# Four-layer graph network stack in raw Bass: five engine programs, software-pipelined over 128 graphs in five chains, with hand-written semaphores

A Trainium2 kernel in raw Bass, reviewed for correctness before it was run.

## The reference

~~~python
import numpy as np
import jax
import jax.numpy as jnp
def _softmax(x, axis=-1):
    return jax.nn.softmax(x, axis=axis)
def _gelu(x):
    return jax.nn.gelu(x, approximate=True)
def _silu(x):
    return jax.nn.silu(x)
def _sigmoid(x):
    return jax.nn.sigmoid(x)
def _layernorm(x, axis=-1, eps=1e-05):
    m = jnp.mean(x, axis=axis, keepdims=True)
    v = jnp.var(x, axis=axis, keepdims=True)
    return (x - m) / jnp.sqrt(v + eps)
def _scatter_add(tgt, idx, src, axis=0):
    return tgt.at[idx].add(src)
def _segment_sum(src, seg, n):
    return jax.ops.segment_sum(src, seg, n)
kernel_name = 'mk_adj_preln_d4_adj_r2_3e9f16'
def setup_inputs(seed: int=0):
    np.random.seed(seed)
    _w = jnp.asarray
    def _rec_inputs():
        import jax
        import jax.numpy as jnp
        _gk = jax.random.key(seed)
        x = 7.22e-05 + 1 * jax.random.normal(jax.random.fold_in(_gk, 1), (128, 128, 256), jnp.float32)
        _a = jax.random.bernoulli(jax.random.fold_in(_gk, 2), 0.03125, (128, 128))
        _a = jnp.logical_or(_a, jnp.swapaxes(_a, -1, -2))
        _a = jnp.logical_or(_a, jnp.eye(128, dtype=bool))
        adj = _a.astype(jnp.int32)
        return (x, adj)
    x, adj = _rec_inputs()
    def _L0_gnn_setup():
        import jax, jax.numpy as jnp
        import numpy as np
        LEAKY_ALPHA = 0.01
        NEG_INF = -1000000000.0
        LN_EPS = 1e-05
        def _gat_heads(x, adj, W, a):
            O = W.shape[-1]
            Wh = jnp.einsum('bnf,hfo->bhno', x, W)
            f1 = jnp.einsum('bhno,ho->bhn', Wh, a[:, :O])
            f2 = jnp.einsum('bhno,ho->bhn', Wh, a[:, O:])
            e = f1[:, :, :, None] + f2[:, :, None, :]
            e = jnp.where(e > 0, e, LEAKY_ALPHA * e)
            e = jnp.where(adj[None, None] > 0, e, NEG_INF)
            attn = jax.nn.softmax(e, axis=-1)
            return jnp.einsum('bhnm,bhmo->bhno', attn, Wh)
        key = jax.random.key(seed)
        ks = jax.random.split(key, 10)
        B, N, F_in, F_hid, H, F_out, D_ff = (8, 1024, 256, 256, 4, 256, 256)
        s = 0.05
        return {'enc_inputs': jax.random.normal(ks[0], (B, N, F_in), jnp.float32), 'adj': jax.random.randint(ks[1], (N, N), 0, 2, jnp.int32), 'W_heads': jax.random.normal(ks[2], (H, F_in, F_hid), jnp.float32) * s, 'a_heads': jax.random.normal(ks[3], (H, 2 * F_hid), jnp.float32) * s, 'W_out': jax.random.normal(ks[4], (H * F_hid, F_out), jnp.float32) * s, 'a_out': jax.random.normal(ks[5], (2 * F_out,), jnp.float32) * s, 'w1': jax.random.normal(ks[6], (F_out, D_ff), jnp.float32) * s, 'b1': jnp.zeros((D_ff,), jnp.float32), 'w2': jax.random.normal(ks[7], (D_ff, F_out), jnp.float32) * s, 'b2': jnp.zeros((F_out,), jnp.float32), 'ln_gamma': jnp.ones((F_out,), jnp.float32), 'ln_beta': jnp.zeros((F_out,), jnp.float32)}
    _L0_gnn_all = _L0_gnn_setup()
    _L0_gnn_in = {k: v for k, v in _L0_gnn_all.items() if k in ('W_heads', 'a_heads', 'W_out', 'a_out', 'w1', 'b1', 'w2', 'b2', 'ln_gamma', 'ln_beta')}
    del _L0_gnn_all
    def _L1_gnn_setup():
        import jax, jax.numpy as jnp
        import numpy as np
        D_MODEL = 256
        NUM_HEADS = 8
        D_HEAD = D_MODEL // NUM_HEADS
        B, N = (4, 1024)
        key = jax.random.key(seed)
        ks = jax.random.split(key, 10)
        s = 1.0 / np.sqrt(D_MODEL)
        inp = {'h': jax.random.normal(ks[0], (B, N, D_MODEL), dtype=jnp.float32), 'adj': jax.random.randint(ks[1], (N, N), 0, 2, dtype=jnp.int32), 'Wq': jax.random.uniform(ks[2], (D_MODEL, D_MODEL), jnp.float32, -s, s), 'bq': jax.random.uniform(ks[3], (D_MODEL,), jnp.float32, -s, s), 'Wk': jax.random.uniform(ks[4], (D_MODEL, D_MODEL), jnp.float32, -s, s), 'bk': jax.random.uniform(ks[5], (D_MODEL,), jnp.float32, -s, s), 'Wv': jax.random.uniform(ks[6], (D_MODEL, D_MODEL), jnp.float32, -s, s), 'bv': jax.random.uniform(ks[7], (D_MODEL,), jnp.float32, -s, s), 'Wo': jax.random.uniform(ks[8], (D_MODEL, D_MODEL), jnp.float32, -s, s), 'bo': jax.random.uniform(ks[9], (D_MODEL,), jnp.float32, -s, s)}
        return inp
    _L1_gnn_all = _L1_gnn_setup()
    _L1_gnn_in = {k: v for k, v in _L1_gnn_all.items() if k in ('Wq', 'bq', 'Wk', 'bk', 'Wv', 'bv', 'Wo', 'bo')}
    del _L1_gnn_all
    def _L2_gnn_setup():
        import jax, jax.numpy as jnp
        import numpy as np
        B, K, DIN, DOUT = (32, 64, 256, 256)
        key = jax.random.key(seed)
        k1, k2, k3, k4 = jax.random.split(key, 4)
        x = jax.random.normal(k1, (B, K, DIN), dtype=jnp.float32)
        adj = jax.random.randint(k2, (K, K), 0, 2, dtype=jnp.int32)
        W = jax.random.normal(k3, (DOUT, 2 * DIN), dtype=jnp.float32) * 0.02
        b = jax.random.normal(k4, (DOUT,), dtype=jnp.float32) * 0.02
        return {'x': x, 'adj': adj, 'W': W, 'b': b}
    _L2_gnn_all = _L2_gnn_setup()
    _L2_gnn_in = {k: v for k, v in _L2_gnn_all.items() if k in ('W', 'b')}
    del _L2_gnn_all
    def _L3_gnn_setup():
        import jax, jax.numpy as jnp
        import numpy as np
        B, N, F, F1 = (512, 75, 256, 128)
        NEG = -1000000000.0
        ALPHA = 0.2
        key = jax.random.key(seed)
        k1, k2, k3, k4 = jax.random.split(key, 4)
        X = jax.random.normal(k1, (B, N, F), dtype=jnp.float32)
        A = jax.random.randint(k2, (N, N), 0, 2, dtype=jnp.int32)
        W = jax.random.normal(k3, (F, F1), dtype=jnp.float32) * (1.0 / np.sqrt(F))
        a = jax.random.normal(k4, (2, F1, 1), dtype=jnp.float32) * (1.0 / np.sqrt(F1))
        return {'X': X, 'A': A, 'W': W, 'a': a}
    _L3_gnn_all = _L3_gnn_setup()
    _L3_gnn_in = {k: v for k, v in _L3_gnn_all.items() if k in ('W', 'a')}
    del _L3_gnn_all
    return {'x': x, 'adj': adj, 'L0_gnn_W_heads': _L0_gnn_in['W_heads'], 'L0_gnn_a_heads': _L0_gnn_in['a_heads'], 'L0_gnn_W_out': _L0_gnn_in['W_out'], 'L0_gnn_a_out': _L0_gnn_in['a_out'], 'L0_gnn_w1': _L0_gnn_in['w1'], 'L0_gnn_b1': _L0_gnn_in['b1'], 'L0_gnn_w2': _L0_gnn_in['w2'], 'L0_gnn_b2': _L0_gnn_in['b2'], 'L0_gnn_ln_gamma': _L0_gnn_in['ln_gamma'], 'L0_gnn_ln_beta': _L0_gnn_in['ln_beta'], 'L1_gnn_Wq': _L1_gnn_in['Wq'], 'L1_gnn_bq': _L1_gnn_in['bq'], 'L1_gnn_Wk': _L1_gnn_in['Wk'], 'L1_gnn_bk': _L1_gnn_in['bk'], 'L1_gnn_Wv': _L1_gnn_in['Wv'], 'L1_gnn_bv': _L1_gnn_in['bv'], 'L1_gnn_Wo': _L1_gnn_in['Wo'], 'L1_gnn_bo': _L1_gnn_in['bo'], 'L2_gnn_W': _L2_gnn_in['W'], 'L2_gnn_b': _L2_gnn_in['b'], 'L3_gnn_W': _L3_gnn_in['W'], 'L3_gnn_a': _L3_gnn_in['a']}
def reference(x, adj, L0_gnn_W_heads, L0_gnn_a_heads, L0_gnn_W_out, L0_gnn_a_out, L0_gnn_w1, L0_gnn_b1, L0_gnn_w2, L0_gnn_b2, L0_gnn_ln_gamma, L0_gnn_ln_beta, L1_gnn_Wq, L1_gnn_bq, L1_gnn_Wk, L1_gnn_bk, L1_gnn_Wv, L1_gnn_bv, L1_gnn_Wo, L1_gnn_bo, L2_gnn_W, L2_gnn_b, L3_gnn_W, L3_gnn_a):
    import jax
    import jax.numpy as jnp
    def _L0_gnn_ref(enc_inputs, adj, W_heads, a_heads, W_out, a_out, w1, b1, w2, b2, ln_gamma, ln_beta):
        import jax, jax.numpy as jnp
        import numpy as np
        LEAKY_ALPHA = 0.01
        NEG_INF = -1000000000.0
        LN_EPS = 1e-05
        def _gat_heads(x, adj, W, a):
            O = W.shape[-1]
            Wh = jnp.einsum('bnf,hfo->bhno', x, W)
            f1 = jnp.einsum('bhno,ho->bhn', Wh, a[:, :O])
            f2 = jnp.einsum('bhno,ho->bhn', Wh, a[:, O:])
            e = f1[:, :, :, None] + f2[:, :, None, :]
            e = jnp.where(e > 0, e, LEAKY_ALPHA * e)
            e = jnp.where(adj[None, None] > 0, e, NEG_INF)
            attn = jax.nn.softmax(e, axis=-1)
            return jnp.einsum('bhnm,bhmo->bhno', attn, Wh)
        B, N, _ = enc_inputs.shape
        h = jax.nn.elu(_gat_heads(enc_inputs, adj, W_heads, a_heads))
        h = jnp.transpose(h, (0, 2, 1, 3)).reshape(B, N, -1)
        out = _gat_heads(h, adj, W_out[None], a_out[None])[:, 0]
        out = jax.nn.elu(out)
        ffn = jnp.maximum(out @ w1 + b1, 0.0) @ w2 + b2
        y = ffn + out
        mu = jnp.mean(y, axis=-1, keepdims=True)
        var = jnp.var(y, axis=-1, keepdims=True)
        return (y - mu) / jnp.sqrt(var + LN_EPS) * ln_gamma + ln_beta
    def _L1_gnn_ref(h, adj, Wq, bq, Wk, bk, Wv, bv, Wo, bo):
        import jax, jax.numpy as jnp
        import numpy as np
        D_MODEL = 256
        NUM_HEADS = 8
        D_HEAD = D_MODEL // NUM_HEADS
        B, N = (4, 1024)
        b, n, _ = h.shape
        def split_heads(x):
            return x.reshape(b, n, NUM_HEADS, D_HEAD).transpose(0, 2, 1, 3)
        q = split_heads(h @ Wq.T + bq)
        k = split_heads(h @ Wk.T + bk)
        v = split_heads(h @ Wv.T + bv)
        scale = 1.0 / np.sqrt(D_HEAD)
        scores = jnp.einsum('bhqd,bhkd->bhqk', q, k) * scale
        mask = (adj == 0)[None, None, :, :]
        scores = jnp.where(mask, -jnp.inf, scores)
        attn = jax.nn.softmax(scores, axis=-1)
        out = jnp.einsum('bhqk,bhkd->bhqd', attn, v)
        out = out.transpose(0, 2, 1, 3).reshape(b, n, D_MODEL)
        return out @ Wo.T + bo
    def _L2_gnn_ref(x, adj, W, b):
        import jax, jax.numpy as jnp
        import numpy as np
        B, K, DIN, DOUT = (32, 64, 256, 256)
        Din = x.shape[-1]
        Wi, Wj = (W[:, :Din], W[:, Din:])
        mi = jnp.einsum('bkd,od->bko', x, Wi)
        mj = jnp.einsum('bkd,od->bko', x, Wj)
        a = adj.astype(x.dtype)
        deg = a.sum(axis=1)
        out = deg[None, :, None] * (mi + b) + jnp.einsum('ij,bjo->bio', a, mj)
        return out
    def _L3_gnn_ref(X, A, W, a):
        import jax, jax.numpy as jnp
        import numpy as np
        B, N, F, F1 = (512, 75, 256, 128)
        NEG = -1000000000.0
        ALPHA = 0.2
        h = jnp.einsum('bnf,fo->bno', X, W)
        att_self = jnp.einsum('bno,od->bnd', h, a[0])
        att_neigh = jnp.einsum('bno,od->bnd', h, a[1])
        e = att_self + jnp.swapaxes(att_neigh, 1, 2)
        e = jax.nn.leaky_relu(e, ALPHA)
        adj = A.astype(h.dtype)
        e = e + NEG * (1.0 - adj)[None, :, :]
        alpha = jax.nn.softmax(e, axis=-1)
        out = jnp.einsum('bij,bjo->bio', alpha, h)
        return jnp.concatenate([out, h], axis=-1)
    h = jnp.maximum(_layernorm(x, axis=-1), 0.0)
    x = x + _L0_gnn_ref(h, adj, L0_gnn_W_heads, L0_gnn_a_heads, L0_gnn_W_out, L0_gnn_a_out, L0_gnn_w1, L0_gnn_b1, L0_gnn_w2, L0_gnn_b2, L0_gnn_ln_gamma, L0_gnn_ln_beta)
    h = jnp.maximum(_layernorm(x, axis=-1), 0.0)
    x = x + _L1_gnn_ref(h, adj, L1_gnn_Wq, L1_gnn_bq, L1_gnn_Wk, L1_gnn_bk, L1_gnn_Wv, L1_gnn_bv, L1_gnn_Wo, L1_gnn_bo)
    h = jnp.maximum(_layernorm(x, axis=-1), 0.0)
    x = x + _L2_gnn_ref(h, adj, L2_gnn_W, L2_gnn_b)
    h = jnp.maximum(_layernorm(x, axis=-1), 0.0)
    x = x + _L3_gnn_ref(h, adj, L3_gnn_W, L3_gnn_a)
    return x
_drawn_inputs = setup_inputs
def setup_inputs(seed=0):
    import zlib
    import numpy as np
    out = dict(_drawn_inputs(seed))
    spreads = {'L0_gnn_b1': (0.0, 0.1),
     'L0_gnn_b2': (0.0, 0.1),
     'L0_gnn_ln_gamma': (1.0, 0.2),
     'L0_gnn_ln_beta': (0.0, 0.1)}
    factors = {'L0_gnn_a_out': 3.944,
     'L1_gnn_Wq': 8.0,
     'L1_gnn_bq': 42.668,
     'L1_gnn_Wk': 8.0,
     'L1_gnn_bk': 64.0,
     'L1_gnn_bv': 4.41,
     'L3_gnn_a': 8.0}
    for name, (base, spread) in spreads.items():
        noise = np.random.default_rng([zlib.crc32(name.encode()), seed]).standard_normal(out[name].shape)
        drawn = base * np.exp(spread * noise) if base else spread * noise
        out[name] = jnp.asarray(drawn.astype(out[name].dtype))
    for name, factor in factors.items():
        out[name] = (out[name] * factor).astype(out[name].dtype)
    return out
~~~

## The kernel

A first version; none has passed the check yet.

The kernel runs all four pre-norm residual graph layers for 128 graphs while each graph stays in one of eight SBUF slots. The work is cut into chains A to E, with A working on graph i, B on i-1 and so on. Every engine walks a fixed order of steps per round, with an unrolled prologue and epilogue around a `Fori` loop. Each step has its own semaphore counting graphs, and PSUM is split by chain into 2+2+1+2+1 banks. Attention masks are added on TensorE as `-1e11`, the score vectors `W·a` are computed once in setup, and load, store and slot reuse run on the sync queue.

~~~python
import concourse.bass as bass
from concourse import mybir
from contextlib import ExitStack
ALU = mybir.AluOpType
ACT = mybir.ActivationFunctionType
AX = mybir.AxisListType
F32 = mybir.dt.float32
BF16 = mybir.dt.bfloat16
I32 = mybir.dt.int32
EPS = 1e-5
MASKED = -1e11
SLOPE_L0 = 0.01
SLOPE_L3 = 0.2
HEADS_L1 = 8
SLOTS = 8
CHAINS = "ABCDE"
PE_ORDER = """
B_o D_zT C_fT D_qkv A_zT E_zT C_s A_wh D_s E_m A_fT C_pT B_hT C_o E_am A_s C_hT E_zT3 D_pT B_wh E_h C_hid E_fT
D_o E_s C_ffn D_oT A_pT D_out E_pT E_o
""".split()
ACT_ORDER = """
D_hT B_exp A_hT D_qc E_hT C_slope C_exp A_whc_hi A_whc_lo C_attn D_exp C_oexp B_hTc_lo A_slope E_hT3 C_hTc
D_pTc_lo A_exp B_whc E_hc C_hidc E_slope D_oTc E_exp A_attn E_attn
""".split()
DVE_ORDER = """
D_stats A_stats D_z E_stats A_z C_fTc E_z B_h D_kc D_vc C_max A_fcopy C_recip D_max E_mj A_fTc B_hTc_hi E_x3
C_h E_z3 A_max D_pTc_hi A_norm E_fTc D_on E_max C_y E_recip C_x1 D_x2 E_left
""".split()
POOL_ORDER = """
C_xb D_rstd A_rstd D_xb E_rstd E_rstd3 C_hb E_right C_rstd
""".split()
STEP_SEMAPHORES = """
A_stats A_moments A_var A_rstd A_z A_zT A_hT A_f A_fcopy A_wh_hi A_wh_lo A_whc_hi A_whc_lo A_fT A_fTc A_s A_slope A_leaky
A_max A_shift A_exp A_sum A_recip A_norm A_pT A_attn
B_o B_exp B_min B_h B_hT B_hTc_lo B_hTc_hi B_wh B_whc
C_fT C_fTc C_s C_slope C_leaky C_max C_exp C_recip C_pT C_attn C_o C_oexp C_min C_h C_hb C_hT C_hTc C_hid C_hidc C_ffn C_y
C_stats C_moments C_var C_rstd C_xb C_g C_x1
D_stats D_moments D_var D_rstd D_z D_xb D_zT D_hT D_q D_kv D_qc D_kc D_vc D_s D_max D_shift D_exp D_pT D_pTc_lo D_pTc_hi
D_o D_recip D_on D_oT D_oTc D_out D_x2
E_stats E_moments E_var E_rstd E_z E_zT E_hT E_m E_mj E_xm E_am E_x3
E_stats3 E_moments3 E_var3 E_rstd3 E_z3 E_zT3 E_hT3 E_h E_hc E_fT E_fTc E_s E_slope E_leaky E_max E_exp E_recip E_pT E_attn
E_o E_left E_right
""".split()
def gnn_stack(nc, x, adj, w_heads, a_heads, w_out, a_out, w1, b1, w2, b2, gamma, beta,
              wqT, bq, wkT, bk, wvT, bv, woT, bo, wijT, b_l2, w_l3, a_l3, out):
    GRAPHS, N, D = x.shape
    P = 128
    assert N == P and D == 2 * P
    K = D // P
    H0 = w_heads.shape[0]
    HD = H0 * D
    KH = HD // P
    DH = D // HEADS_L1
    HPC = P // DH
    F3 = w_l3.shape[1]
    SCALE = float(DH) ** -0.5
    with ExitStack() as ctx:
        def sb(name, shape, dt=F32):
            return ctx.enter_context(nc.sbuf_tensor(name, shape, dt))
        def ps(name, shape):
            return ctx.enter_context(nc.psum_tensor(name, shape, F32))
        def sem(name):
            return ctx.enter_context(nc.semaphore(name))
        ident = sb("ident", [P, P])
        ident_bf = sb("ident_bf", [P, P], BF16)
        rows = sb("rows", [2 * H0, 2 * H0, P])
        head_of = sb("head_of", [P, HPC])
        adj_i = sb("adj_i", [P, P], I32)
        adj_f = sb("adj_f", [P, P])
        adjT = sb("adjT", [P, P])
        mask = sb("mask", [P, P], BF16)
        deg = sb("deg", [P, 1])
        minus_half = sb("minus_half", [P, 1])
        wh_w = sb("wh_w", [P, K, H0, D])
        wa_w = sb("wa_w", [P, K, 2 * H0])
        a0_b = sb("a0_b", [P, H0, 2 * D])
        wout_w = sb("wout_w", [P, KH, D + 2])
        aout_b = sb("aout_b", [P, 2 * D])
        w1_w = sb("w1_w", [P, K, D])
        w2_w = sb("w2_w", [P, K, D])
        b1_c = sb("b1_c", [P, K])
        b2_b = sb("b2_b", [P, D])
        gamma_b = sb("gamma_b", [P, D])
        beta_b = sb("beta_b", [P, D])
        wq_w = sb("wq_w", [P, K, D])
        wk_w = sb("wk_w", [P, K, D])
        wv_w = sb("wv_w", [P, K, D])
        wo_w = sb("wo_w", [P, K, D])
        bq_c = sb("bq_c", [P, K])
        bk_c = sb("bk_c", [P, K])
        bv_b = sb("bv_b", [P, D])
        bo_b = sb("bo_b", [P, D])
        wij_w = sb("wij_w", [P, K, 2 * D])
        bl2_b = sb("bl2_b", [P, D])
        w3_w = sb("w3_w", [P, K, F3 + 2])
        a3_b = sb("a3_b", [P, 2 * F3])
        products = sb("products", [P, D])
        xs = sb("xs", [P, SLOTS, D])
        A_st, A_mv, A_ve, A_rs = sb("A_st", [P, 6]), sb("A_mv", [P, 2]), sb("A_ve", [P, 1]), sb("A_rs", [P, 1])
        A_z, A_hT = sb("A_z_t", [P, D]), sb("A_hT_t", [P, D])
        A_f, A_fT = sb("A_f_t", [P, 2 * H0]), sb("A_fT_t", [2 * H0, P])
        A_l = sb("A_l", [P, H0, P])
        A_m, A_sum, A_rec = sb("A_m", [P, H0]), sb("A_sum_t", [P, H0]), sb("A_rec", [P, H0])
        whs = sb("whs", [P, H0, D])
        attnT = sb("attnT", [P, H0, P])
        B_e = sb("B_e", [P, HD])
        B_hT = sb("B_hT_t", [P, KH, P])
        wh2 = sb("wh2", [P, D + 2])
        C_fT = sb("C_fT_t", [2, P])
        C_l, C_aT = sb("C_l", [P, P]), sb("C_aT", [P, P])
        C_m, C_sum, C_rec = sb("C_m", [P, 1]), sb("C_sum", [P, 1]), sb("C_rec", [P, 1])
        C_e, C_h, C_hb, C_hT, C_hid = (sb(n, [P, D]) for n in ("C_e", "C_h_t", "C_hb_t", "C_hT_t", "C_hid_t"))
        C_y, C_g = sb("C_y_t", [P, D]), sb("C_g_t", [P, D])
        C_st, C_mv, C_ve, C_rs = sb("C_st", [P, 6]), sb("C_mv", [P, 2]), sb("C_ve", [P, 1]), sb("C_rs", [P, 1])
        D_st, D_mv, D_ve, D_rs = sb("D_st", [P, 6]), sb("D_mv", [P, 2]), sb("D_ve", [P, 1]), sb("D_rs", [P, 1])
        D_z, D_hT = sb("D_z_t", [P, D]), sb("D_hT_t", [P, D])
        D_q = sb("D_q_t", [P, K, P])
        D_k = sb("D_k_t", [P, K, HPC, P])
        D_v = sb("D_v_t", [P, HEADS_L1, DH + 1])
        D_s = sb("D_s_t", [P, HEADS_L1, P])
        D_pT = sb("D_pT_t", [P, HEADS_L1, P])
        D_m, D_rec = sb("D_m", [P, HEADS_L1]), sb("D_rec", [P, HEADS_L1])
        D_o, D_oT = sb("D_o_t", [P, D]), sb("D_oT_t", [P, D])
        E_st, E_mv, E_ve, E_rs = sb("E_st", [P, 6]), sb("E_mv", [P, 2]), sb("E_ve", [P, 1]), sb("E_rs", [P, 1])
        E_z, E_hT = sb("E_z_t", [P, D]), sb("E_hT_t", [P, D])
        E_mj = sb("E_mj_t", [P, D])
        E_h = sb("E_h_t", [P, F3 + 2])
        E_fT = sb("E_fT_t", [2, P])
        E_l, E_aT = sb("E_l", [P, P]), sb("E_aT", [P, P])
        E_m, E_sum, E_rec = sb("E_m_t", [P, 1]), sb("E_sum", [P, 1]), sb("E_rec", [P, 1])
        pA = ps("pA", [P, 2, 512])
        pB = ps("pB", [P, 2, 512])
        pC = ps("pC", [P, 512])
        pD = ps("pD", [P, 2, 512])
        pE = ps("pE", [P, 512])
        S = {name: sem(name) for name in STEP_SEMAPHORES}
        weights_loaded = sem("weights_loaded")
        zeroed = sem("zeroed")
        consts_built = sem("consts_built")
        adj_ready = sem("adj_ready")
        adjT_done = sem("adjT_done")
        deg_ready = sem("deg_ready")
        dve_setup = sem("dve_setup")
        x_loaded = sem("x_loaded")
        stored = sem("stored")
        def slot(g):
            return xs[:, g % SLOTS, :]
        def done(eng, name, g):
            eng.wait_ge(S[name], g + 1)
        def done_apart(eng, name, g):
            eng.wait_ge(consts_built, 4)
            done(eng, name, g)
        def done_before(eng, name, g):
            if not (isinstance(g, int) and g == 0):
                eng.wait_ge(S[name], g)
        def rounds(eng, order, steps):
            def one(i):
                for name in order:
                    g = i - CHAINS.index(name[0])
                    if not isinstance(g, int) or 0 <= g < GRAPHS:
                        steps[name](g)
            for i in range(len(CHAINS)):
                one(i)
            with eng.Fori(len(CHAINS), GRAPHS) as i:
                one(i)
            for i in range(GRAPHS, GRAPHS + len(CHAINS) - 1):
                one(i)
        small_loads = [
            (b1_c[:, :], b1),
            (bq_c[:, :], bq),
            (bk_c[:, :], bk),
            (b2_b[:, :], b2.partition_broadcast(P)),
            (gamma_b[:, :], gamma.partition_broadcast(P)),
            (beta_b[:, :], beta.partition_broadcast(P)),
            (bv_b[:, :], bv.partition_broadcast(P)),
            (bo_b[:, :], bo.partition_broadcast(P)),
            (bl2_b[:, :], b_l2.partition_broadcast(P)),
            (aout_b[:, :], a_out.partition_broadcast(P)),
            (a3_b[:, :], a_l3.rearrange("t f one -> (t f one)").partition_broadcast(P)),
            (a0_b[:, :, :].rearrange("p h d -> p (h d)"), a_heads.rearrange("h d -> (h d)").partition_broadcast(P)),
        ]
        loads = [(adj_i[:, :], adj)]
        loads += [(wh_w[:, c, :, :], w_heads[:, c * P:(c + 1) * P, :].rearrange("h p d -> p h d")) for c in range(K)]
        loads += [(wout_w[:, :, 0:D], w_out.rearrange("(k p) d -> p k d", p=P)),
                  (w3_w[:, :, 0:F3], w_l3.rearrange("(k p) d -> p k d", p=P))]
        loads += [(t[:, :, :], w.rearrange("(k p) d -> p k d", p=P))
                  for t, w in ((w1_w, w1), (w2_w, w2), (wq_w, wqT), (wk_w, wkT), (wv_w, wvT), (wo_w, woT), (wij_w, wijT))]
        LOADED = 16 * (len(loads) + len(small_loads))
        block = ctx.enter_context(nc.Block())
        @block.sync
        def _(sp):
            for dst, src in loads:
                sp.dma_start(dst, src).then_inc(weights_loaded, 16)
            def load(g, freed):
                if freed:
                    sp.wait_ge(stored, 16 * (g - SLOTS + 1))
                if not (isinstance(g, int) and g == 0):
                    sp.wait_ge(x_loaded, 16 * g)
                sp.dma_start(slot(g), x[g]).then_inc(x_loaded, 16)
            def store(g):
                done(sp, "E_left", g)
                done(sp, "E_right", g)
                sp.dma_start(out[g], slot(g)).then_inc(stored, 16)
            for g in range(SLOTS):
                load(g, freed=False)
            with sp.Fori(0, GRAPHS - SLOTS) as g:
                store(g)
                load(g + SLOTS, freed=True)
            for g in range(GRAPHS - SLOTS, GRAPHS):
                sp.wait_ge(stored, 16 * g)
                store(g)
            sp.wait_ge(stored, 16 * GRAPHS)
        @block.gpsimd
        def _(pool):
            pool.memset(ident[:, :], 0.0).then_inc(zeroed, 1)
            pool.memset(rows[:, :, :], 0.0).then_inc(zeroed, 1)
            pool.memset(head_of[:, :], 1.0).then_inc(zeroed, 1)
            pool.memset(minus_half[:, :], -0.5).then_inc(zeroed, 1)
            pool.wait_ge(zeroed, 4)
            pool.affine_select(out=ident[:, :], in_=ident[:, :], compare_op=ALU.not_equal, fill=1.0, base=0,
                               pattern=[[-1, P]], channel_multiplier=1).then_inc(consts_built, 1)
            pool.affine_select(out=rows[:, :, :], in_=rows[:, :, :], compare_op=ALU.not_equal, fill=1.0, base=0,
                               pattern=[[-1, 2 * H0], [0, P]], channel_multiplier=1).then_inc(consts_built, 1)
            pool.affine_select(out=head_of[:, :], in_=head_of[:, :], compare_op=ALU.is_ge, fill=0.0, base=0,
                               pattern=[[-DH, HPC]], channel_multiplier=1).then_inc(consts_built, 1)
            pool.wait_ge(consts_built, 3)
            pool.affine_select(out=head_of[:, :], in_=head_of[:, :], compare_op=ALU.is_ge, fill=0.0, base=DH - 1,
                               pattern=[[DH, HPC]], channel_multiplier=-1).then_inc(consts_built, 1)
            pool.wait_ge(weights_loaded, LOADED)
            def rstd(chain, var, result, ve, rs):
                def step(g):
                    done(pool, chain + var, g)
                    pool.tensor_tensor(rs[:, :], ve[:, :], minus_half[:, :], ALU.pow).then_inc(S[chain + result], 1)
                return step
            def C_xb(g):
                done(pool, "A_z", g)
                pool.tensor_tensor(slot(g), slot(g), beta_b[:, :], ALU.add).then_inc(S["C_xb"], 1)
            def C_hb_step(g):
                done(pool, "C_h", g)
                pool.tensor_tensor(C_hb[:, :], C_h[:, :], b2_b[:, :], ALU.add).then_inc(S["C_hb"], 1)
            def D_xb(g):
                done(pool, "D_z", g)
                pool.tensor_tensor(slot(g), slot(g), bo_b[:, :], ALU.add).then_inc(S["D_xb"], 1)
            def E_right(g):
                done(pool, "E_hc", g)
                done(pool, "E_z3", g)
                right = xs[:, g % SLOTS, F3:D]
                pool.tensor_tensor(right, right, E_h[:, 0:F3], ALU.add).then_inc(S["E_right"], 1)
            rounds(pool, POOL_ORDER, {
                "A_rstd": rstd("A", "_var", "_rstd", A_ve, A_rs), "C_xb": C_xb, "C_hb": C_hb_step,
                "C_rstd": rstd("C", "_var", "_rstd", C_ve, C_rs),
                "D_rstd": rstd("D", "_var", "_rstd", D_ve, D_rs), "D_xb": D_xb,
                "E_rstd": rstd("E", "_var", "_rstd", E_ve, E_rs),
                "E_rstd3": rstd("E", "_var3", "_rstd3", E_ve, E_rs), "E_right": E_right,
            })
        @block.scalar
        def _(act):
            for dst, src in small_loads:
                act.dma_start(dst, src).then_inc(weights_loaded, 16)
            act.wait_ge(weights_loaded, LOADED)
            def relu_copy(after, signal, dst, src):
                def step(g):
                    done(act, after, g)
                    act.activation(dst, src, ACT.Relu).then_inc(S[signal], 1)
                return step
            def copy(after, signal, dst, src):
                def step(g):
                    done(act, after, g)
                    act.activation(dst, src, ACT.Copy).then_inc(S[signal], 1)
                return step
            def A_whc_hi(g):
                done(act, "A_wh_hi", g)
                done_before(act, "B_o", g)
                act.activation(whs[:, 2:4, :].rearrange("p h d -> p (h d)"), pA[:, 1, :], ACT.Copy).then_inc(S["A_whc_hi"], 1)
            def A_whc_lo(g):
                done(act, "A_wh_lo", g)
                act.activation(whs[:, 0:2, :].rearrange("p h d -> p (h d)"), pA[:, 0, :], ACT.Copy).then_inc(S["A_whc_lo"], 1)
            def A_slope(g):
                done(act, "A_s", g)
                act.activation(A_l[:, :, :].rearrange("p h m -> p (h m)"), pA[:, 0, :], ACT.Copy, scale=SLOPE_L0)\
                   .then_inc(S["A_slope"], 1)
            def A_exp(g):
                done(act, "A_shift", g)
                flat = A_l[:, :, :].rearrange("p h m -> p (h m)")
                act.activation(flat, flat, ACT.Exp).then_inc(S["A_exp"], 1)
            def A_attn(g):
                done(act, "A_pT", g)
                done_before(act, "B_o", g)
                act.activation(attnT[:, :, :].rearrange("p h m -> p (h m)"), pA[:, 1, :], ACT.Copy).then_inc(S["A_attn"], 1)
            def B_exp(g):
                done(act, "B_o", g)
                act.activation(B_e[:, :], pB[:, :, :].rearrange("p b n -> p (b n)"), ACT.Exp).then_inc(S["B_exp"], 1)
            def B_hTc_lo(g):
                done(act, "B_hT", g)
                act.activation(B_hT[:, 0:4, :].rearrange("p k n -> p (k n)"), pB[:, 0, :], ACT.Copy).then_inc(S["B_hTc_lo"], 1)
            def B_whc(g):
                done(act, "B_wh", g)
                done_before(act, "C_o", g)
                act.activation(wh2[:, :], pB[:, 0, 0:D + 2], ACT.Copy).then_inc(S["B_whc"], 1)
            def slope(chain, dst, src, alpha):
                def step(g):
                    done(act, chain + "_s", g)
                    act.activation(dst, src, ACT.Copy, scale=alpha).then_inc(S[chain + "_slope"], 1)
                return step
            def exp_and_sum(chain, t, minus_max, total):
                def step(g):
                    done(act, chain + "_max", g)
                    act.activation(t[:, :], t[:, :], ACT.Exp, bias=minus_max[:, :], accum_out=total[:, :])\
                       .then_inc(S[chain + "_exp"], 1)
                return step
            def C_oexp(g):
                done(act, "C_o", g)
                done(act, "C_recip", g)
                act.activation(C_e[:, :], pC[:, 0:D], ACT.Exp, scale=C_rec[:, :]).then_inc(S["C_oexp"], 1)
            def C_hidc(g):
                done(act, "C_hid", g)
                act.activation(C_hid[:, 0:P], pC[:, 0:P], ACT.Relu, bias=b1_c[:, 0:1])
                act.activation(C_hid[:, P:D], pC[:, P:D], ACT.Relu, bias=b1_c[:, 1:2]).then_inc(S["C_hidc"], 1)
            def D_qc(g):
                done(act, "D_q", g)
                act.activation(D_q[:, 0, :], pD[:, 0, 0:P], ACT.Identity, bias=bq_c[:, 0:1])
                act.activation(D_q[:, 1, :], pD[:, 0, P:D], ACT.Identity, bias=bq_c[:, 1:2]).then_inc(S["D_qc"], 1)
            def D_exp(g):
                done(act, "D_shift", g)
                flat = D_s[:, :, :].rearrange("p h m -> p (h m)")
                act.activation(flat, flat, ACT.Exp, scale=SCALE).then_inc(S["D_exp"], 1)
            def E_hc(g):
                done(act, "E_h", g)
                done_before(act, "E_right", g)
                act.activation(E_h[:, :], pE[:, 0:F3 + 2], ACT.Copy).then_inc(S["E_hc"], 1)
            rounds(act, ACT_ORDER, {
                "A_hT": relu_copy("A_zT", "A_hT", A_hT[:, :], pA[:, 0, 0:D]),
                "A_whc_hi": A_whc_hi, "A_whc_lo": A_whc_lo, "A_slope": A_slope, "A_exp": A_exp, "A_attn": A_attn,
                "B_exp": B_exp, "B_hTc_lo": B_hTc_lo, "B_whc": B_whc,
                "C_slope": slope("C", C_l[:, :], pC[:, 0:P], SLOPE_L0),
                "C_exp": exp_and_sum("C", C_l, C_m, C_sum),
                "C_attn": copy("C_pT", "C_attn", C_aT[:, :], pC[:, P:2 * P]),
                "C_oexp": C_oexp,
                "C_hTc": copy("C_hT", "C_hTc", C_hT[:, :], pC[:, D:2 * D]),
                "C_hidc": C_hidc,
                "D_hT": relu_copy("D_zT", "D_hT", D_hT[:, :], pD[:, 0, 0:D]),
                "D_qc": D_qc, "D_exp": D_exp,
                "D_pTc_lo": copy("D_pT", "D_pTc_lo", D_pT[:, 0:4, :].rearrange("p h n -> p (h n)"), pD[:, 0, :]),
                "D_oTc": copy("D_oT", "D_oTc", D_oT[:, :], pD[:, 1, 0:D]),
                "E_hT": relu_copy("E_zT", "E_hT", E_hT[:, :], pE[:, 0:D]),
                "E_hT3": relu_copy("E_zT3", "E_hT3", E_hT[:, :], pE[:, D:2 * D]),
                "E_hc": E_hc,
                "E_slope": slope("E", E_l[:, :], pE[:, 384:512], SLOPE_L3),
                "E_exp": exp_and_sum("E", E_l, E_m, E_sum),
                "E_attn": copy("E_pT", "E_attn", E_aT[:, :], pE[:, 256:384]),
            })
        @block.vector
        def _(dve):
            dve.wait_ge(weights_loaded, LOADED)
            dve.wait_ge(consts_built, 4)
            dve.tensor_copy(adj_f[:, :], adj_i[:, :]).then_inc(adj_ready, 1)
            dve.wait_ge(adj_ready, 1)
            dve.tensor_reduce(deg[:, :], adj_f[:, :], AX.X, ALU.add).then_inc(dve_setup, 1)
            dve.tensor_scalar(products[:, 0:P], adj_f[:, :], 0.0, -1.0, ALU.is_gt, ALU.add).then_inc(deg_ready, 1)
            dve.wait_ge(deg_ready, 1)
            dve.tensor_scalar(mask[:, :], products[:, 0:P], -MASKED, None, ALU.mult).then_inc(dve_setup, 1)
            dve.tensor_copy(ident_bf[:, :], ident[:, :]).then_inc(dve_setup, 1)
            dve.memset(D_v[:, :, :], 1.0).then_inc(dve_setup, 1)
            dve.wait_ge(dve_setup, 4)
            count = 4
            dots = [(wh_w[:, c, h, :], a0_b[:, h, t * D:(t + 1) * D], wa_w[:, c, t * H0 + h:t * H0 + h + 1])
                    for c in range(K) for h in range(H0) for t in range(2)]
            dots += [(wout_w[:, c, 0:D], aout_b[:, t * D:(t + 1) * D], wout_w[:, c, D + t:D + t + 1])
                     for c in range(KH) for t in range(2)]
            dots += [(w3_w[:, c, 0:F3], a3_b[:, t * F3:(t + 1) * F3], w3_w[:, c, F3 + t:F3 + t + 1])
                     for c in range(K) for t in range(2)]
            for w, a, dot in dots:
                dve.tensor_tensor_reduce(products[:, 0:a.shape[1]], w, a, 1.0, 0.0, ALU.mult, ALU.add, dot)\
                   .then_inc(dve_setup, 1)
                count += 1
                dve.wait_ge(dve_setup, count)
            dve.wait_ge(adjT_done, 1)
            dve.tensor_copy(adjT[:, :], pA[:, 0, 0:P]).then_inc(dve_setup, 1)
            assert count + 1 == 5 + len(dots)
            def norm_steps(eng_x, chain, suffix, st, mv, ve, after):
                def stats(g):
                    dve.wait_ge(consts_built, 4)
                    after(g)
                    dve.bn_stats(st[:, :], eng_x(g)).then_inc(S[chain + "_stats" + suffix], 1)
                    done_apart(dve, chain + "_stats" + suffix, g)
                    dve.bn_aggr(mv[:, :], st[:, :]).then_inc(S[chain + "_moments" + suffix], 1)
                    done(dve, chain + "_moments" + suffix, g)
                    dve.tensor_scalar(ve[:, :], mv[:, 1:2], EPS, None, ALU.add).then_inc(S[chain + "_var" + suffix], 1)
                return stats
            def normalise(chain, suffix, z, mv, rs):
                def step(g):
                    done(dve, chain + "_rstd" + suffix, g)
                    dve.tensor_scalar(z[:, :], slot(g), mv[:, 0:1], rs[:, 0:1], ALU.subtract, ALU.mult)\
                       .then_inc(S[chain + "_z" + suffix], 1)
                return step
            def copy(after, signal, dst, src):
                def step(g):
                    done(dve, after, g)
                    dve.tensor_copy(dst, src).then_inc(S[signal], 1)
                return step
            def A_max(g):
                done(dve, "A_slope", g)
                flat = A_l[:, :, :].rearrange("p h m -> p (h m)")
                dve.tensor_tensor(flat, pA[:, 0, :], flat, ALU.max).then_inc(S["A_leaky"], 1)
                done(dve, "A_leaky", g)
                dve.tensor_reduce(A_m[:, :], A_l[:, :, :], AX.X, ALU.max).then_inc(S["A_max"], 1)
                done(dve, "A_max", g)
                for h in range(H0):
                    last = dve.tensor_scalar(A_l[:, h, :], A_l[:, h, :], A_m[:, h:h + 1], None, ALU.subtract)
                last.then_inc(S["A_shift"], 1)
            def A_norm(g):
                done(dve, "A_exp", g)
                dve.tensor_reduce(A_sum[:, :], A_l[:, :, :], AX.X, ALU.add).then_inc(S["A_sum"], 1)
                done(dve, "A_sum", g)
                dve.reciprocal(A_rec[:, :], A_sum[:, :]).then_inc(S["A_recip"], 1)
                done(dve, "A_recip", g)
                for h in range(H0):
                    last = dve.tensor_scalar(A_l[:, h, :], A_l[:, h, :], A_rec[:, h:h + 1], None, ALU.mult)
                last.then_inc(S["A_norm"], 1)
            def B_h(g):
                done(dve, "B_exp", g)
                dve.tensor_scalar(B_e[:, :], B_e[:, :], 1.0, -1.0, ALU.min, ALU.add).then_inc(S["B_min"], 1)
                done(dve, "B_min", g)
                dve.tensor_tensor(B_e[:, :], pB[:, :, :].rearrange("p b n -> p (b n)"), B_e[:, :], ALU.max)\
                   .then_inc(S["B_h"], 1)
            def minus_max(chain, m, t, scores):
                def step(g):
                    done(dve, chain + "_slope", g)
                    dve.tensor_tensor(t[:, :], scores, t[:, :], ALU.max).then_inc(S[chain + "_leaky"], 1)
                    done(dve, chain + "_leaky", g)
                    dve.tensor_reduce(m[:, :], t[:, :], AX.X, ALU.max, negate=True).then_inc(S[chain + "_max"], 1)
                return step
            def recip(chain, r, total):
                def step(g):
                    done(dve, chain + "_exp", g)
                    dve.reciprocal(r[:, :], total[:, :]).then_inc(S[chain + "_recip"], 1)
                return step
            def C_h_step(g):
                done(dve, "C_oexp", g)
                dve.tensor_scalar(C_e[:, :], C_e[:, :], 1.0, -1.0, ALU.min, ALU.add).then_inc(S["C_min"], 1)
                done(dve, "C_min", g)
                done_before(dve, "C_hb", g)
                dve.scalar_tensor_tensor(out=C_h[:, :], in0=pC[:, 0:D], scalar=C_rec[:, :], in1=C_e[:, :],
                                         op0=ALU.mult, op1=ALU.max).then_inc(S["C_h"], 1)
            def C_y_step(g):
                done(dve, "C_ffn", g)
                done(dve, "C_hb", g)
                dve.tensor_tensor(C_y[:, :], pC[:, D:2 * D], C_hb[:, :], ALU.add).then_inc(S["C_y"], 1)
                C_stats(g)
            def C_after_y(g):
                done(dve, "C_y", g)
            C_stats = norm_steps(lambda g: C_y[:, :], "C", "", C_st, C_mv, C_ve, C_after_y)
            def C_x1(g):
                dve.scalar_tensor_tensor(out=C_g[:, :], in0=C_y[:, :], scalar=C_mv[:, 0:1], in1=gamma_b[:, :],
                                         op0=ALU.subtract, op1=ALU.mult).then_inc(S["C_g"], 1)
                done(dve, "C_g", g)
                done(dve, "C_rstd", g)
                done(dve, "C_xb", g)
                dve.scalar_tensor_tensor(out=slot(g), in0=C_g[:, :], scalar=C_rs[:, 0:1], in1=slot(g),
                                         op0=ALU.mult, op1=ALU.add).then_inc(S["C_x1"], 1)
            def D_kc(g):
                done(dve, "D_kv", g)
                for c in range(K):
                    src = pD[:, 1, c * P:(c + 1) * P].unsqueeze(1).to_broadcast([P, HPC, P])
                    own = head_of[:, :].unsqueeze(2).to_broadcast([P, HPC, P])
                    last = dve.scalar_tensor_tensor(out=D_k[:, c, :, :], in0=src, scalar=bk_c[:, c:c + 1], in1=own,
                                                    op0=ALU.add, op1=ALU.mult)
                last.then_inc(S["D_kc"], 1)
            def D_vc(g):
                heads = lambda t: t.rearrange("p (h d) -> p h d", h=HEADS_L1)
                dve.tensor_tensor(D_v[:, :, 0:DH], heads(pD[:, 1, D:2 * D]), heads(bv_b[:, :]), ALU.add)\
                   .then_inc(S["D_vc"], 1)
            def D_max(g):
                done(dve, "D_s", g)
                s = pD[:, :, :].rearrange("p b (h n) -> p (b h) n", n=P)
                dve.tensor_reduce(D_m[:, :], s, AX.X, ALU.max).then_inc(S["D_max"], 1)
                done(dve, "D_max", g)
                dve.tensor_tensor(D_s[:, :, :], s, D_m[:, :].unsqueeze(2).to_broadcast([P, HEADS_L1, P]), ALU.subtract)\
                   .then_inc(S["D_shift"], 1)
            def D_on(g):
                done(dve, "D_o", g)
                o = pD[:, 0, 0:HEADS_L1 * (DH + 1)].rearrange("p (h d) -> p h d", h=HEADS_L1)
                dve.reciprocal(D_rec[:, :].unsqueeze(2), o[:, :, DH:DH + 1]).then_inc(S["D_recip"], 1)
                done(dve, "D_recip", g)
                dve.tensor_tensor(D_o[:, :].rearrange("p (h d) -> p h d", h=HEADS_L1), o[:, :, 0:DH],
                                  D_rec[:, :].unsqueeze(2).to_broadcast([P, HEADS_L1, DH]), ALU.mult)\
                   .then_inc(S["D_on"], 1)
            def D_x2(g):
                done(dve, "D_out", g)
                done(dve, "D_xb", g)
                dve.tensor_tensor(slot(g), pD[:, 1, D:2 * D], slot(g), ALU.add).then_inc(S["D_x2"], 1)
            def E_mj_step(g):
                done(dve, "E_m", g)
                dve.tensor_tensor(E_mj[:, :], pE[:, D:2 * D], bl2_b[:, :], ALU.add).then_inc(S["E_mj"], 1)
                dve.scalar_tensor_tensor(out=slot(g), in0=pE[:, 0:D], scalar=deg[:, :], in1=slot(g),
                                         op0=ALU.mult, op1=ALU.add).then_inc(S["E_xm"], 1)
            def E_x3(g):
                done(dve, "E_am", g)
                done(dve, "E_xm", g)
                dve.tensor_tensor(slot(g), pE[:, 0:D], slot(g), ALU.add).then_inc(S["E_x3"], 1)
                E_stats3(g)
            E_stats3 = norm_steps(slot, "E", "3", E_st, E_mv, E_ve, lambda g: done(dve, "E_x3", g))
            def E_left(g):
                done(dve, "E_o", g)
                done(dve, "E_recip", g)
                left = xs[:, g % SLOTS, 0:F3]
                dve.scalar_tensor_tensor(out=left, in0=pE[:, 384:512], scalar=E_rec[:, :], in1=left,
                                         op0=ALU.mult, op1=ALU.add).then_inc(S["E_left"], 1)
            rounds(dve, DVE_ORDER, {
                "A_stats": norm_steps(slot, "A", "", A_st, A_mv, A_ve, lambda g: dve.wait_ge(x_loaded, 16 * (g + 1))),
                "A_z": normalise("A", "", A_z, A_mv, A_rs),
                "A_fcopy": copy("A_f", "A_fcopy", A_f[:, :], pA[:, 0, 0:2 * H0]),
                "A_fTc": copy("A_fT", "A_fTc", A_fT[:, :], pA[0:2 * H0, 1, 0:P]),
                "A_max": A_max, "A_norm": A_norm,
                "B_h": B_h,
                "B_hTc_hi": copy("B_hT", "B_hTc_hi", B_hT[:, 4:8, :].rearrange("p k n -> p (k n)"), pB[:, 1, :]),
                "C_fTc": copy("C_fT", "C_fTc", C_fT[:, :], pC[0:2, 256:256 + P]),
                "C_max": minus_max("C", C_m, C_l, pC[:, 0:P]), "C_recip": recip("C", C_rec, C_sum),
                "C_h": C_h_step, "C_y": C_y_step, "C_x1": C_x1,
                "D_stats": norm_steps(slot, "D", "", D_st, D_mv, D_ve, lambda g: done(dve, "C_x1", g)),
                "D_z": normalise("D", "", D_z, D_mv, D_rs),
                "D_kc": D_kc, "D_vc": D_vc, "D_max": D_max,
                "D_pTc_hi": copy("D_pT", "D_pTc_hi", D_pT[:, 4:8, :].rearrange("p h n -> p (h n)"), pD[:, 1, :]),
                "D_on": D_on, "D_x2": D_x2,
                "E_stats": norm_steps(slot, "E", "", E_st, E_mv, E_ve, lambda g: done(dve, "D_x2", g)),
                "E_z": normalise("E", "", E_z, E_mv, E_rs),
                "E_mj": E_mj_step, "E_x3": E_x3,
                "E_z3": normalise("E", "3", E_z, E_mv, E_rs),
                "E_fTc": copy("E_fT", "E_fTc", E_fT[:, :], pE[0:2, 256:384]),
                "E_max": minus_max("E", E_m, E_l, pE[:, 384:512]), "E_recip": recip("E", E_rec, E_sum),
                "E_left": E_left,
            })
        @block.tensor
        def _(pe):
            pe.wait_ge(consts_built, 4)
            pe.wait_ge(adj_ready, 1)
            pe.transpose(pA[:, 0, 0:P], adj_f[:, :], ident[:, :]).then_inc(adjT_done, 1)
            pe.wait_ge(weights_loaded, LOADED)
            pe.wait_ge(dve_setup, 5 + len([0] * (2 * K * H0 + 2 * KH + 2 * K)))
            def transposes(dst, src, n):
                for j in range(n):
                    last = pe.transpose(dst[:, j * P:(j + 1) * P], src[:, j * P:(j + 1) * P], ident[:, :])
                return last
            def add_mask(dst, heads):
                m = mask[:, :] if heads == 1 else mask[:, :].unsqueeze(1).to_broadcast([P, heads, P])
                pe.matmul(dst, ident_bf[:, :], m, start=True, stop=False)
            def project(dst, hT, w):
                for k in range(K):
                    last = pe.matmul(dst, hT[:, k * P:(k + 1) * P], w[:, k, :], start=(k == 0), stop=(k == K - 1))
                return last
            def A_zT(g):
                done(pe, "A_z", g)
                done_before(pe, "A_attn", g)
                transposes(pA[:, 0, :], A_z, K).then_inc(S["A_zT"], 1)
            def A_wh(g):
                done(pe, "A_hT", g)
                project(pA[:, 0, 0:2 * H0], A_hT, wa_w).then_inc(S["A_f"], 1)
                project(pA[:, 1, :], A_hT, wh_w[:, :, 2:4, :].rearrange("p k h d -> p k (h d)")).then_inc(S["A_wh_hi"], 1)
                done(pe, "A_fcopy", g)
                project(pA[:, 0, :], A_hT, wh_w[:, :, 0:2, :].rearrange("p k h d -> p k (h d)")).then_inc(S["A_wh_lo"], 1)
            def A_fT_step(g):
                done(pe, "A_whc_hi", g)
                pe.transpose(pA[0:2 * H0, 1, 0:P], A_f[:, :], ident[:, :]).then_inc(S["A_fT"], 1)
            def A_s(g):
                done(pe, "A_fTc", g)
                done(pe, "A_whc_lo", g)
                add_mask(pA[:, 0, :].rearrange("p (h m) -> p h m", h=H0), H0)
                pe.matmul(pA[:, 0, :], A_fT[:, :], rows[:, 0:H0, :].rearrange("r h m -> r (h m)"), start=False, stop=False)
                for h in range(H0):
                    last = pe.matmul(pA[:, 0, h * P:(h + 1) * P], rows[:, H0 + h, :], A_fT[:, :],
                                     start=False, stop=(h == H0 - 1))
                last.then_inc(S["A_s"], 1)
            def A_pT(g):
                done(pe, "A_norm", g)
                transposes(pA[:, 1, :], A_l[:, :, :].rearrange("p h m -> p (h m)"), H0).then_inc(S["A_pT"], 1)
            def B_o(g):
                done(pe, "A_attn", g)
                done_before(pe, "B_whc", g)
                for h in range(H0):
                    last = pe.matmul(pB[:, h // 2, (h % 2) * D:(h % 2 + 1) * D], attnT[:, h, :], whs[:, h, :],
                                     start=True, stop=True)
                last.then_inc(S["B_o"], 1)
            def B_hT_step(g):
                done(pe, "B_h", g)
                transposes(pB[:, :, :].rearrange("p b n -> p (b n)"), B_e, KH).then_inc(S["B_hT"], 1)
            def B_wh(g):
                done(pe, "B_hTc_lo", g)
                for k in range(KH):
                    if k == KH // 2:
                        done(pe, "B_hTc_hi", g)
                    last = pe.matmul(pB[:, 0, 0:D + 2], B_hT[:, k, :], wout_w[:, k, :], start=(k == 0), stop=(k == KH - 1))
                last.then_inc(S["B_wh"], 1)
            def C_fT_step(g):
                done(pe, "B_whc", g)
                done_before(pe, "C_y", g)
                pe.transpose(pC[0:2, 256:256 + P], wh2[:, D:D + 2], ident[:, :]).then_inc(S["C_fT"], 1)
            def one_head(dst, fT, signal):
                add_mask(dst, 1)
                pe.matmul(dst, fT[:, :], rows[0:2, 0, :], start=False, stop=False)
                pe.matmul(dst, rows[0:2, 1, :], fT[:, :], start=False, stop=True).then_inc(S[signal], 1)
            def C_s(g):
                done(pe, "C_fTc", g)
                one_head(pC[:, 0:P], C_fT, "C_s")
            def C_pT(g):
                done(pe, "C_exp", g)
                pe.transpose(pC[:, P:2 * P], C_l[:, :], ident[:, :]).then_inc(S["C_pT"], 1)
            def C_o(g):
                done(pe, "C_attn", g)
                pe.matmul(pC[:, 0:D], C_aT[:, :], wh2[:, 0:D], start=True, stop=True).then_inc(S["C_o"], 1)
            def C_hT_step(g):
                done(pe, "C_h", g)
                transposes(pC[:, D:2 * D], C_h, K).then_inc(S["C_hT"], 1)
            def transposed_product(dst, w, hT):
                for c in range(K):
                    for k in range(K):
                        last = pe.matmul(dst[:, c * P:(c + 1) * P], w[:, k, c * P:(c + 1) * P], hT[:, k * P:(k + 1) * P],
                                         start=(k == 0), stop=(k == K - 1))
                return last
            def C_hid_step(g):
                done(pe, "C_hTc", g)
                transposed_product(pC[:, 0:D], w1_w, C_hT).then_inc(S["C_hid"], 1)
            def C_ffn(g):
                done(pe, "C_hidc", g)
                project(pC[:, D:2 * D], C_hid, w2_w).then_inc(S["C_ffn"], 1)
            def D_zT(g):
                done(pe, "D_z", g)
                done_before(pe, "D_x2", g)
                transposes(pD[:, 0, :], D_z, K).then_inc(S["D_zT"], 1)
            def D_qkv(g):
                done(pe, "D_hT", g)
                transposed_product(pD[:, 0, 0:D], wq_w, D_hT).then_inc(S["D_q"], 1)
                transposed_product(pD[:, 1, 0:D], wk_w, D_hT)
                project(pD[:, 1, D:2 * D], D_hT, wv_w).then_inc(S["D_kv"], 1)
            def D_s_step(g):
                done(pe, "D_qc", g)
                done(pe, "D_kc", g)
                done(pe, "D_vc", g)
                for c in range(K):
                    add_mask(pD[:, c, :].rearrange("p (h m) -> p h m", h=HPC), HPC)
                    last = pe.matmul(pD[:, c, :], D_q[:, c, :], D_k[:, c, :, :].rearrange("p h m -> p (h m)"),
                                     start=False, stop=True)
                last.then_inc(S["D_s"], 1)
            def D_pT_step(g):
                done(pe, "D_exp", g)
                transposes(pD[:, :, :].rearrange("p b n -> p (b n)"), D_s[:, :, :].rearrange("p h m -> p (h m)"), HEADS_L1)\
                    .then_inc(S["D_pT"], 1)
            def D_o_step(g):
                done(pe, "D_pTc_lo", g)
                for h in range(HEADS_L1):
                    if h == HPC:
                        done(pe, "D_pTc_hi", g)
                    last = pe.matmul(pD[:, 0, h * (DH + 1):(h + 1) * (DH + 1)], D_pT[:, h, :], D_v[:, h, :],
                                     start=True, stop=True)
                last.then_inc(S["D_o"], 1)
            def D_oT_step(g):
                done(pe, "D_on", g)
                transposes(pD[:, 1, :], D_o, K).then_inc(S["D_oT"], 1)
            def D_out(g):
                done(pe, "D_oTc", g)
                project(pD[:, 1, D:2 * D], D_oT, wo_w).then_inc(S["D_out"], 1)
            def E_zT(g):
                done(pe, "E_z", g)
                done_before(pe, "E_left", g)
                transposes(pE[:, 0:D], E_z, K).then_inc(S["E_zT"], 1)
            def E_m(g):
                done(pe, "E_hT", g)
                project(pE[:, :], E_hT, wij_w).then_inc(S["E_m"], 1)
            def E_am(g):
                done(pe, "E_mj", g)
                done(pe, "E_xm", g)
                pe.matmul(pE[:, 0:D], adjT[:, :], E_mj[:, :], start=True, stop=True).then_inc(S["E_am"], 1)
            def E_zT3(g):
                done(pe, "E_z3", g)
                transposes(pE[:, D:2 * D], E_z, K).then_inc(S["E_zT3"], 1)
            def E_h_step(g):
                done(pe, "E_hT3", g)
                project(pE[:, 0:F3 + 2], E_hT, w3_w).then_inc(S["E_h"], 1)
            def E_fT_step(g):
                done(pe, "E_hc", g)
                pe.transpose(pE[0:2, 256:384], E_h[:, F3:F3 + 2], ident[:, :]).then_inc(S["E_fT"], 1)
            def E_s(g):
                done(pe, "E_fTc", g)
                one_head(pE[:, 384:512], E_fT, "E_s")
            def E_pT(g):
                done(pe, "E_exp", g)
                pe.transpose(pE[:, 256:384], E_l[:, :], ident[:, :]).then_inc(S["E_pT"], 1)
            def E_o(g):
                done(pe, "E_attn", g)
                pe.matmul(pE[:, 384:512], E_aT[:, :], E_h[:, 0:F3], start=True, stop=True).then_inc(S["E_o"], 1)
            rounds(pe, PE_ORDER, {
                "A_zT": A_zT, "A_wh": A_wh, "A_fT": A_fT_step, "A_s": A_s, "A_pT": A_pT,
                "B_o": B_o, "B_hT": B_hT_step, "B_wh": B_wh,
                "C_fT": C_fT_step, "C_s": C_s, "C_pT": C_pT, "C_o": C_o, "C_hT": C_hT_step, "C_hid": C_hid_step,
                "C_ffn": C_ffn,
                "D_zT": D_zT, "D_qkv": D_qkv, "D_s": D_s_step, "D_pT": D_pT_step, "D_o": D_o_step, "D_oT": D_oT_step,
                "D_out": D_out,
                "E_zT": E_zT, "E_m": E_m, "E_am": E_am, "E_zT3": E_zT3, "E_h": E_h_step, "E_fT": E_fT_step, "E_s": E_s,
                "E_pT": E_pT, "E_o": E_o,
            })
def kernel(**inputs):
    import numpy as np
    import concourse.bacc as bacc
    from concourse import mybir as mb
    from concourse.bass_utils import run_bass_kernel_spmd as run
    def transposed(a):
        return np.ascontiguousarray(np.asarray(a).T)
    def columns(a):
        return transposed(np.asarray(a).reshape(-1, 128))
    plain = lambda name: np.ascontiguousarray(np.asarray(inputs[name]))
    w_l2 = plain("L2_gnn_W")
    d = w_l2.shape[0]
    arrays = {
        "x": plain("x"), "adj": plain("adj"),
        "w_heads": plain("L0_gnn_W_heads"), "a_heads": plain("L0_gnn_a_heads"),
        "w_out": plain("L0_gnn_W_out"), "a_out": plain("L0_gnn_a_out"),
        "w1": plain("L0_gnn_w1"), "b1": columns(inputs["L0_gnn_b1"]), "w2": plain("L0_gnn_w2"), "b2": plain("L0_gnn_b2"),
        "gamma": plain("L0_gnn_ln_gamma"), "beta": plain("L0_gnn_ln_beta"),
        "wqT": transposed(inputs["L1_gnn_Wq"]), "bq": columns(inputs["L1_gnn_bq"]),
        "wkT": transposed(inputs["L1_gnn_Wk"]), "bk": columns(inputs["L1_gnn_bk"]),
        "wvT": transposed(inputs["L1_gnn_Wv"]), "bv": plain("L1_gnn_bv"),
        "woT": transposed(inputs["L1_gnn_Wo"]), "bo": plain("L1_gnn_bo"),
        "wijT": np.ascontiguousarray(np.concatenate([w_l2[:, :d].T, w_l2[:, d:].T], axis=1)),
        "b_l2": plain("L2_gnn_b"),
        "w_l3": plain("L3_gnn_W"), "a_l3": plain("L3_gnn_a"),
    }
    nc = bacc.Bacc("TRN2", target_bir_lowering=False, num_devices=1)
    args = [nc.dram_tensor(f"in_{n}", a.shape, mb.dt.from_np(a.dtype), kind="ExternalInput").ap()
            for n, a in arrays.items()]
    out = nc.dram_tensor("out_x", arrays["x"].shape, mb.dt.float32, kind="ExternalOutput").ap()
    gnn_stack(nc, *args, out)
    r = run(nc, [{f"in_{n}": a for n, a in arrays.items()}], core_ids=[0])
    return r.results[0]["out_x"]
~~~

## The check

The check is the build for the chip, then a run in the instruction-level simulator with its race detector on. The run must end, and the outputs must be finite and agree with the reference within bounds. The ways it can end:

A. it passes
B. a data race: two accesses to the same memory (SBUF, PSUM or DRAM) that nothing orders, a PSUM bank conflict among them
C. a semaphore race: a wait that different increments can meet, or an increment or clear that is not ordered with a wait and can change what the wait sees
D. deadlock or hang: instructions wait on each other for ever, whether the build finds the cycle, the simulator stops, or the run times out
E. NaN or inf turns up in an output or on the way
F. wrong values: finite, but they differ from the reference by more than the check allows
G. a read of memory that was never written or still holds another tile's data, or an access out of bounds
H. the build refuses the kernel: no space, an operand or instruction that the hardware rules do not allow, or a check of the builder such as low-precision accumulation
I. the chip stops the program with an error

## The review, before the run

**Deadlock.** One round was walked through the four step orders.
- PE `A_wh` stops at `done(pe, "A_fcopy", g)`. DVE reaches `A_fcopy` after `C_max`, which needs ACT `C_slope`, which needs PE `C_s`, and `C_s` is ahead of `A_wh`.
- `B_whc` waits for `C_o` of the previous graph. That runs in the same round, and PE issues `C_o` before `B_wh`.
- `A_whc_hi` and `A_attn` wait for `B_o` of the previous graph, which is first in `PE_ORDER`.
- Pool `C_rstd` is last and DVE `C_x1` is late, so they agree.
- `E_hc`→`E_fT`→`E_fTc`→`E_s`→`E_slope`→`E_max`→`E_exp`→`E_pT`→`E_attn`→`E_o` follows every engine's order.

No cycle was found. Prologue and epilogue rounds are subsets of this one.

**Counts.**
- `LOADED` is 16·(12+12)=384, and both queues together issue 24 DMAs.
- `dots` has 16+16+4=36 entries. `dve_setup` ends at 4+36+1=41, and PE waits for 5+36=41.
- is replaced by: Semaphores number 124+9=133, below the 256 on the core, of which some are reserved.
- `x_loaded` has one load in flight, because `load` waits for `16 * g` first. Stores are serial too. No wait can be met by the wrong DMA.

**PSUM.** 8 banks of 8 are used.
- pC and pE have one owner at a time, PE or one reader. Re-entry is guarded by `done_before(pe, "C_y", g)` and `done_before(pe, "E_left", g)`.
- pA bank 0: `A_hT` and `A_fcopy` finish before `A_wh_lo`, and `A_whc_lo` before `A_s`. `A_slope` precedes `A_max`.
- pA bank 1: `A_whc_hi` precedes `A_fT`. `A_fTc` precedes `A_pT` through `A_norm`, and `A_attn` precedes the next graph.
- pB and pD: the lo/hi copies read different banks. `B_wh` and `D_o` write only bank 0, after the lo copy. `D_zT` waits for `D_x2`.
- Accumulation groups in one bank never interleave. `add_mask` starts over the whole output region and later matmuls use `start=False`.

**Slots.** Pool and DVE alternate on `slot(g)`: `A_z`→`C_xb`→`C_x1`→`D_z`→`D_xb`→`D_x2`→`E_xm`→`E_x3`→`E_z3`. Then `E_left` and `E_right` write disjoint halves. The store waits for both, and the next load waits for `stored`. Five graphs are live in eight slots.

**SBUF reuse.** Each write after read was followed to a wait. `whs` and `attnT` are guarded by `B_o`, `wh2` by `C_o`, `E_h` by `E_right` and PE order. `C_sum` is guarded by `C_recip`, and `E_sum` by DVE order through `E_max`. Every same-engine read after write on DVE has a wait, direct or transitive. `C_h` reading `C_rec` is ordered through `C_oexp`.

**Values.**
- `rows` gives f1[n] from the first matmul and f2[m] from the second.
- `head_of` selects 32 channels per head; the 33rd column of `D_v` is the row sum.
- `deg*mi + A(mj+b)` equals the reference.
- ELU as max(h, min(exp h, 1)-1) is right, and leaky ReLU as max(s, αs) is right.
- Masked scores reach the exponential at about -1e9 or lower and give 0. Each row has its diagonal edge.
- All of `wa_w`, column 32 of `D_v` and the extra columns of `wout_w` and `w3_w` are written before PE starts.

**Doubtful.** The least trusted place is `pool.tensor_tensor(rs[:, :], ve[:, :], minus_half[:, :], ALU.pow)`, since the build must accept pow in that form on GpSimd. Next are register-held slot offsets together with register-held wait values, especially on `bn_stats`. The extra `wait_ge(consts_built, 4)` waits there order nothing new. In `A_s` the only `stop=True` covers 128 of the 512 columns. The Trainium skill's "PSUM — Partial Sum Buffer" page says the last-matmul flag has no observable effect, so only a simulator check of its own could object.

Chances: A 0.52, B 0.09, C 0.03, D 0.05, E 0.03, F 0.08, G 0.03, H 0.16, I 0.01.

Forecast: A.

## The result

The version passed the check.

## Why

The version passed, so the build accepted it, the run ended, the race detector found nothing to refuse, and the values met the bounds. What follows is read from the code. No run with a part left out is shown, so every slip named below is not run.

**Step order.** PE stops inside `A_wh` at `done(pe, "A_fcopy", g)`. On DVE, `A_fcopy` stands behind `C_max`, which needs `C_slope` on ACT, which needs `C_s` on PE. `PE_ORDER` has `C_s` before `A_wh`, so the wait is met. Swapping those two names would close a cycle.

`B_whc` waits for the previous graph's `C_o`, and `PE_ORDER` has `C_o` before `B_wh` in that same round.

**Rounds.** `rounds` runs 5 unrolled rounds, 123 loop trips and 4 closing rounds. The bound test `0 <= g < GRAPHS` gives every chain exactly 128 graphs. Each ordinary step semaphore therefore counts graphs one by one, and `wait_ge(S[name], g + 1)` has one meaning.

**Setup counts.** DVE raises `dve_setup` 4 + 36 + 1 = 41 times, and PE waits for 5 + 36 = 41. The last increment is the `adjT` copy out of `pA`. The first graph step that writes that bank, `A_zT`, also waits for `A_z`, which DVE issues after the copy, so the count of 41 is not the only thing that keeps the two apart.

**Loads.** `weights_loaded` is shared by 24 DMAs on two queues. It is safe because every waiter asks for the whole 384.

`x_loaded` is shared by 128 DMAs, and `sp.wait_ge(x_loaded, 16 * g)` keeps one in flight at a time. The Trainium skill's "DMA: Bandwidth & Descriptors" page says that early completions of a later DMA can fill the count of an earlier one. Without that line, `A_stats` could read a partly loaded slot.

**PSUM.** The five tensors take 2+2+1+2+1 = 8 banks. In pC and pE the owner passes by a wait at every step, and the next graph enters through `done_before(pe, "C_y", g)` and `done_before(pe, "E_left", g)`.

In pD, `D_o` writes bank 0 after `D_pTc_lo`, while DVE may still copy bank 1. `D_oT` writes bank 1 only after PE has waited for `D_pTc_hi` in `D_o`. Dropping that second wait would leave heads 4 to 7 of `D_pT` unordered with their reader.

**Buffers used again.** `done_before(act, "B_o", g)` protects `whs` and `attnT` from the next graph. `done_before(dve, "C_hb", g)` protects `C_h` from being rewritten while Pool reads it. Both repeat an earlier wait on the same engine, in `B_exp` of the same round and in the previous graph's `C_y`.

**Masks.** In `A_s`, `add_mask` opens the group over all 512 columns and the later matmuls use `start=False`. A `start=True` on one of the per-head matmuls would have overwritten its own 128 columns, and its bank-wide clear would have left the columns of the later heads to be overwritten too.

An unmasked score is added to an exact 0. A masked one is at most about -1e9 after the 0.01 slope, so its exponential is 0.

**Build.** The SBUF tensors add up to about 117 KiB per partition, against about 208 KiB usable. The pass also shows that `ALU.pow` on GpSimd, slot offsets held in registers and the single short `stop=True` in `A_s` were accepted.

**Not settled.** How far the outputs lie inside the bounds is not shown. Nor is any effect of the extra `consts_built` waits, which order nothing that the DVE setup has not already ordered.

## On a chip

The Trainium skill's "ScalarE: Activation LUTs" page gives a measured error of up to 165 ULP for the chip's table-based exp, and nothing shown says that the simulator reproduces those tables, so agreement within the bounds on a chip is open. The accuracy of `pow` on a chip's GpSimd is open too; nothing shown bears on it.

## The review in hindsight

The forecast was right. The deciding step was walking one round through the four step orders, above all `done(pe, "A_fcopy", g)` against the place of `C_s` in `PE_ORDER`. Next to it stood the counts with real numbers: 384 for the loads, 41 for `dve_setup`, 133 semaphores.

There are two real gaps. The review counted PSUM banks and semaphores but never added up SBUF, although lack of space is one of the ways a build refuses a kernel. The `sb` lines give about 117 KiB per partition, which closes that doubt before any run.

The deadlock section also lists only a handful of waits and then says that no cycle was found. The wait of `A_zT` on the previous graph's `A_attn`, for example, appears only under PSUM, as a guard. It is met because `A_attn` ends the previous round on ACT, ahead of only `E_attn`.

The place named as least trusted, `ALU.pow` on GpSimd, was a fair doubt: nothing printed above says whether the build accepts it, and only the run settled it.

## What to carry to other kernels

In a hand-synchronised pipeline with fixed step lists per engine, follow each wait to the instruction that raises its semaphore, then to every wait ahead of that instruction on its own engine, those in its own step included, in this round and earlier ones, and check that the trail never returns to the wait it started from. When many DMAs share one semaphore, wait for the full total, issue the next ones only behind a wait for all issued so far, or keep one in flight, because partial completions of a later one can fill the count, as noted under Loads. For each PSUM bank, write down the sequence of owners and find the wait at every hand-over, including the one back to the next graph. Add up SBUF as well as PSUM banks and semaphores before forecasting that the build accepts the kernel.
